# A change to a kernel

A Trainium2 kernel in raw Bass. Each change is traced through the code before it is run; then its result is given, and at the end why.

## The inputs

From the reference program:

~~~python
kernel_name = 'mk_adaln_d1_jaxref_r8_9ac680'
_drawn_inputs = setup_inputs
def setup_inputs(seed: int=0):
    np.random.seed(seed)
    _w = jnp.asarray
    def _L0_attn_setup():
        import jax, jax.numpy as jnp
        import numpy as np
        B, S, D = (1, 512, 128)
        H, W = (16, 64)
        HD = D // H
        key = jax.random.key(seed)
        k1, k2, k3 = jax.random.split(key, 3)
        x = jax.random.normal(k1, (B, S, D), dtype=jnp.float32)
        w_qkv = jax.random.normal(k2, (D, 3 * D), dtype=jnp.float32) * 0.02
        w_out = jax.random.normal(k3, (D, D), dtype=jnp.float32) * 0.02
        return {'x': x, 'w_qkv': w_qkv, 'w_out': w_out}
    _L0_attn_in = _L0_attn_setup()
    def _L0_ffn_setup():
        import jax, jax.numpy as jnp
        import numpy as np
        DIM = 128
        HID = 352
        E = 8
        TOPK = 2
        B, S = (4, 128)
        key = jax.random.key(seed)
        k_x, k_g, k1, k2, k3 = jax.random.split(key, 5)
        scale_d = 1.0 / np.sqrt(DIM)
        scale_h = 1.0 / np.sqrt(HID)
        return {'x': jax.random.normal(k_x, (B, S, DIM), dtype=jnp.float32), 'Wg': jax.random.normal(k_g, (E, DIM), dtype=jnp.float32) * scale_d, 'W1': jax.random.normal(k1, (E, HID, DIM), dtype=jnp.float32) * scale_d, 'W3': jax.random.normal(k3, (E, HID, DIM), dtype=jnp.float32) * scale_d, 'W2': jax.random.normal(k2, (E, DIM, HID), dtype=jnp.float32) * scale_h}
    _L0_ffn_in = _L0_ffn_setup()
    _L0_c = _w((lambda *s: np.random.randn(*s).astype(np.float32) * 0.05)(8, 128))
    _L0_wmod = _w((lambda *s: np.random.randn(*s).astype(np.float32) * 0.05)(128, 6 * 128) * 128 ** (-0.5))
    _d = {'L0_attn_x': _L0_attn_in['x'], 'L0_attn_w_qkv': _L0_attn_in['w_qkv'], 'L0_attn_w_out': _L0_attn_in['w_out'], 'L0_ffn_Wg': _L0_ffn_in['Wg'], 'L0_ffn_W1': _L0_ffn_in['W1'], 'L0_ffn_W3': _L0_ffn_in['W3'], 'L0_ffn_W2': _L0_ffn_in['W2'], 'L0_c': _L0_c, 'L0_wmod': _L0_wmod}
    _x0 = _d['L0_attn_x']
    _d['L0_attn_x'] = jax.random.normal(jax.random.fold_in(jax.random.key(seed), 1), (8, 256, 128), dtype=_x0.dtype)
    del _x0
    return _d
def setup_inputs(seed=0):
    import zlib
    import numpy as np
    out = dict(_drawn_inputs(seed))
    spreads = {}
    factors = {'L0_attn_w_qkv': 8.0, 'L0_attn_w_out': 8.0}
    for name, (base, spread) in spreads.items():
        noise = np.random.default_rng([zlib.crc32(name.encode()), seed]).standard_normal(out[name].shape)
        drawn = base * np.exp(spread * noise) if base else spread * noise
        out[name] = jnp.asarray(drawn.astype(out[name].dtype))
    for name, factor in factors.items():
        out[name] = (out[name] * factor).astype(out[name].dtype)
    return out
~~~

## The kernel

This version passes the check below. Parts that the changes do not touch are left out, as marked.

~~~python
from contextlib import ExitStack
import concourse.bass as bass
from concourse import mybir
F32 = mybir.dt.float32
BF16 = mybir.dt.bfloat16
I32 = mybir.dt.int32
U32 = mybir.dt.uint32
ALU = mybir.AluOpType
ACT = mybir.ActivationFunctionType
AX_X = mybir.AxisListType.X
P = 128
B, S, D = 8, 256, 128
H, W = 16, 64
HD = D // H
E, TOPK, HID = 8, 2, 352
EPS = 1e-5
NT = B * S // P
# ... lines 18 to 33 left out
LANE = 40
WIN = W + S
# ... lines 36 to 48 left out
N_CF = _columns(CF, [("ident", P), ("headmask", H), ("iota8", E), ("base8", E), ("tokid", 2 * NT),
                     ("padrow", PAY), ("half", NT)])
N_CR = _columns(CR, [("steps", E * NT), ("tri8", E * E), ("slot", N_LATE * E), ("region", E), ("fours", N_LATE // 4)])
N_CB = _columns(CB, [("ident", P), ("before", P), ("ones", P), ("region", E), ("late", 4 * W), ("none", 4 * W)])
CB_USED = CB["late"][0] + W
def build(nc, x, c_t, wqkv, wout, wmod, wg_t, we, cf, cr, cb, out):
# ... lines 55 to 57 left out
    with ExitStack() as ctx:
        def sb(name, shape, dt=F32):
            return ctx.enter_context(nc.sbuf_tensor(name, shape, dt))
        def sem(name):
            return ctx.enter_context(nc.semaphore(name))
        pairs = [ctx.enter_context(nc.psum_tensor(f"pair{i}", [P, 1024], F32)) for i in range(4)]
        bank = [pairs[i // 2][:, (i % 2) * 512:(i % 2) * 512 + 512] for i in range(8)]
        X, Y, Z = pairs[0], pairs[1], pairs[2]
        Z0, Z1, M0, M1 = bank[4], bank[5], bank[6], bank[7]
# ... lines 67 to 73 left out
        ct_sb = sb("ct_sb", [P, B])
        wqkv_sb = sb("wqkv_sb", [P, 3 * D])
        wout_sb = sb("wout_sb", [P, D])
        wmod_sb = sb("wmod_sb", [P, 6 * D])
        wg_sb = sb("wg_sb", [P, E])
        we_sb = sb("we_sb", [P, E * WE])
        silu_c = sb("silu_c", [P, B])
        warm = sb("warm", [P, 1])
# ... lines 82 to 87 stand in the diff
        quadmask = sb("quadmask", [P, 4])
        perm_o = sb("perm_o", [P, RCOLS])
        x_all = sb("x_all", [P, NT, D])
        stats = sb("stats", [P, NT, 6])
        mv = sb("mv", [P, NT * 2])
        veps = sb("veps", [P, NT])
        rstd = sb("rstd", [P, NT])
        normed = sb("normed", [P, 2, D])
        h_t = sb("h_t", [P, WIN])
        q_sb = sb("q_sb", [P, S])
        qm = [sb(f"qm{i}", [P, 4, S]) for i in range(2)]
        km = [sb(f"km{i}", [P, 4, WIN]) for i in range(2)]
        k_sb = [sb(f"k_sb{i}", [P, WIN]) for i in range(2)]
        v_lane = [sb(f"v_lane{i}", [P, 4 * H, LANE]) for i in range(2)]
# ... lines 102 to 111 left out
        veps2 = sb("veps2", [P, 2])
        rstd2 = sb("rstd2", [P, 2])
# ... lines 114 to 156 left out
        def cf_(name, rows=P):
            a, z = CF[name]
            return cf_sb[0:rows, a:z]
# ... lines 160 to 165 left out
        ident, ident_b, headmask = cf_("ident"), cb_("ident"), cf_("headmask")
        ones_b = cb_("ones")
        late = cb_sb[:, CB["late"][0]:CB["late"][0] + W]
# ... lines 169 to 172 left out
        def half(t, i):
            return t[64 * i:64 * i + 64]
        def mod(b, which):
            return mod_bc[:, (b * 4 + which) * D:(b * 4 + which + 1) * D]
        def x_tile(t):
# ... lines 178 to 183 stand in the diff
        ld_b = sem("ld_b")
        ld_o = sem("ld_o")
        ld_x = sem("ld_x")
        ld_e = sem("ld_e")
        mod_out = sem("mod_out")
        mod_in = sem("mod_in")
        silu_done = sem("silu_done")
        idle_ready = sem("idle_ready")
# ... lines 192 to 200 stand in the diff
        max_x = sem("max_x")
        max_y = sem("max_y")
        rest_ready = sem("rest_ready")
# ... lines 204 to 212 left out
        rstd_ready = sem("rstd_ready")
        normed_ready = sem("normed_ready")
# ... lines 215 to 218 left out
        k_copied = sem("k_copied")
        qm_ready = sem("qm_ready")
        km_pool = sem("km_pool")
        km_dve = sem("km_dve")
# ... lines 223 to 236 left out
        rstd2_ready = sem("rstd2_ready")
# ... lines 238 to 287 left out
        def finish_part(eng, i):
            part = slice(PART * i, PART * i + PART)
            gb = mod(i, 3).unsqueeze(1).to_broadcast([P, PART, D])
            eng.tensor_tensor(fin_b[:, part, :], fin_b[:, part, :], gb, ALU.mult).then_inc(gated_part[i], 1)
            eng.wait_ge(gated_part[i], 1)
            eng.tensor_tensor(fin_b[:, part, :], fin_b[:, part, :], x_all[:, part, :], ALU.add).then_inc(part_done[i], 1)
        def late_fours(eng):
# ... lines 295 to 301 stand in the diff
        ACT_PADS = (5, 6, 7)
        STAGES = (("x", 2), ("h", 1), ("t", 0), ("y", -1))
        LOOPED = N_FIRST - 3
# ... lines 305 to 315 left out
                step(n * 4 + (LOOPED + r), (LOOPED + r) % 4, [c for c, d in STAGES if d < 3 - r], lambda at: None)
        def after(s, n):
            return not isinstance(s, int) or s >= n
# ... lines 319 to 330 stand in the diff
            for r in range(2):
                sp.dma_start(wout_sb[64 * r:64 * r + 64, :], wv[r]).then_inc(ld_o, 16)
            sp.dma_start(wg_sb[:, :], wg_t).then_inc(ld_o, 16)
            sp.dma_start(cr_sb[:, :], cr).then_inc(ld_o, 16)
            sp.wait_ge(mod_done, 1)
            sp.dma_start(mod_rows, mod_s[:, :]).then_inc(mod_out, 16)
            sp.wait_ge(mod_out, 16)
            sp.dma_start(mod_bc[:, :], mod_rows.rearrange("b n -> (b n)").partition_broadcast(P)).then_inc(mod_in, 16)
            sp.dma_start(we_sb[:, :], we).then_inc(ld_e, 16)
            def load(s, r):
                if after(s, 4):
                    sp.wait_ge(xt_done, s - 3)
                    sp.wait_ge(ix_ready, s - 3)
                row = sp.value_load(table[0:1, bass.ds(s, 1)], min_val=0, max_val=N_ROWS - P)
                sp.dma_start(xt_in[r][:, :], routed[bass.ds(row, P), :]).then_inc(xt_loaded[r], 16)
            sp.wait_ge(table_ready, 1)
            for r in range(2):
                sp.wait_ge(scattered[r], 16 + 64 * ((COUNTED + 1 - r) // 2))
            for s in range(N_EARLY):
                load(s, s % 4)
            sp.wait_ge(table_ready, 2)
            for r in range(2):
                sp.wait_ge(scattered[r], 16 + 64 * ((B - r) // 2))
            sp_pads = [e for e in range(E) if e not in ACT_PADS]
            for s in range(N_EARLY, N_FIRST):
                load(s, s % 4)
                if s == N_EARLY:
                    sp.wait_ge(ends_ready, 1)
                if s - N_EARLY < len(sp_pads):
                    pad(sp, sp_pads[s - N_EARLY], padded[0])
            sp.wait_ge(table_ready, 3)
            sp.wait_ge(padded[0], 16 * len(sp_pads))
            sp.wait_ge(padded[1], 16 * len(ACT_PADS))
            for r in scattered:
                sp.wait_ge(r, 16 + 64 * (B // 2))
            n_fours = late_fours(sp)
            with sp.Fori(N_FIRST // 4, n_fours + N_FIRST // 4) as k:
                for r in range(4):
                    load(k * 4 + r, r)
            for r in range(4):
                sp.wait_ge(y_out[r], n_fours * 16 + 4 * N_FIRST)
            rv = ranked.rearrange("(t p k) d -> p t (k d)", k=TOPK, p=P)
            for i in range(PARTS):
                part = slice(PART * i, PART * (i + 1))
                sp.dma_start(fin_y[:, part, :, :].rearrange("p t k d -> p t (k d)"),
                             rv[:, part, :]).then_inc(fin_in[i], 16)
            ov = out.rearrange("b (a p) d -> p (b a) d", p=P)
            for i in range(PARTS):
                part = slice(PART * i, PART * (i + 1))
                sp.wait_ge(part_done[i], 1)
                sp.dma_start(ov[:, part, :], fin_b[:, part, :]).then_inc(fin_out, 16)
            sp.wait_ge(fin_out, 16 * PARTS)
        @block.tensor
        def _(pe):
            mm = pe.matmul
            def warm_up(n):
                for _ in range(n):
                    mm(bank[2], idle[:, 0:P], idle[:, :], start=True, stop=True)
            def norm_t(b, m):
                pe.wait_ge(normed_ready, b + 1)
                pe.transpose(m[:, 0:P], normed[:, 0, :], ident)
                pe.transpose(m[:, P:2 * P], normed[:, 1, :], ident).then_inc(nt_done, 1)
            def project_qk(b):
                pe.wait_ge(ht_ready, b + 1)
                mm(M0[:, 0:S], wqkv_sb[:, 0:D], h_t[:, W:WIN], start=True, stop=True)
                mm(M0[:, S:2 * S], wqkv_sb[:, D:2 * D], h_t[:, W:WIN], start=True, stop=True).then_inc(qk_done, 1)
            def project_v():
                for c in range(4):
                    last = mm(M1[:, c * P:(c + 1) * P], h_t[:, c * W:c * W + 2 * W], wqkv_sb[:, 2 * D:3 * D],
                              start=True, stop=True)
                last.then_inc(v_done, 1)
            def scores(g):
# ... lines 403 to 408 left out
                for n in range(2):
                    for a in range(2):
                        for i in range(2):
                            sv = S_BANKS[2 * i + n].rearrange("p (s k) -> p s k", s=4)
# ... lines 413 to 421 stand in the diff
                for a in range(2):
                    c = 2 * pair + a
                    for j in range(4):
                        last = mm(half(S_BANKS[j], a), group(q_sb, j)[:, c * W:c * W + W],
                                  group(km[par], j)[:, :, c * W:c * W + 2 * W], start=False, stop=True,
                                  skip_group_check=True)
                last.then_inc(s_done, 1)
            def neg_max_t(g):
                pe.wait_ge(nd_ready, g + 1)
                for quad in range(4):
                    last = mm(M1[:, quad * P:quad * P + P], nd_high[:, quad, :, :, 1].rearrange("p j i -> p (j i)"), ident_b, start=True, stop=True)
                last.then_inc(t_done, 1)
            def scores_t(g):
                b, pair = g // 2, g % 2
                par = b % 2
                pe.wait_ge(negt_ready, g + 1)
                if g + 1 < G:
                    pe.wait_ge(max_x, g + 2)
                if g >= 1:
                    pe.wait_ge(exp_x, g)
                    pe.wait_ge(exp_z, g)
                    pe.wait_ge(o_copied, g)
                if pair == 0 and b >= 2:
                    pe.wait_ge(h2t_copied, b - 1)
                if pair == 1 and b >= 1:
                    pe.wait_ge(ont_copied, b)
                if pair == 0:
                    pe.wait_ge(qm_ready, b + 1)
                for j in range(4):
                    mm(F_BANKS[j], group(ones_b, j), group(negt, j), start=True, stop=False, skip_group_check=True)
                for a in range(2):
                    c = 2 * pair + a
                    for j in range(4):
                        fv = F_BANKS[j].rearrange("p (s q) -> p s q", s=4)
                        mm(fv[:, :, a * W:(a + 1) * W], group(k_sb[par], j)[:, c * W:c * W + 2 * W],
                           group(qm[par], j)[:, :, c * W:(c + 1) * W], start=False, stop=False, skip_group_check=True)
                for n in range(2):
                    for i in range(2):
                        fv = F_BANKS[2 * i + n].rearrange("p (s q) -> p s q", s=8)
                        one = half(ident_b, i)[:, 64 * i:64 * i + 64].unsqueeze(1).to_broadcast([W, 8, W])
                        last = mm(half(fv, 1), half(late, i), one, start=False, stop=True, skip_group_check=True)
                last.then_inc(f_done, 1)
            def pv(g):
# ... lines 465 to 468 left out
                for quad in range(4):
                    for a in range(2):
                        c = 2 * pair + a
                        at = (quad // 2) * P + a * W
                        low = HD * (1 - quad % 2)
                        for j in range(4):
                            last = mm(group(Z0, j)[:, at:at + W], v_lane[par][:, c * H + 4 * j + quad, low:low + 32],
                                      pt[:, j, quad * P + a * W:quad * P + a * W + W], start=(quad == 0 and a == 0),
                                      stop=(quad % 2 == 1), skip_group_check=True)
                last.then_inc(pv_done, 1)
            def output_t(e):
# ... lines 480 to 482 left out
                for p in range(2):
                    for r in range(2):
                        at = (2 * p + r) * RCOLS
                        last = mm(M0[:, at:at + RCOLS], o_sb[:, p, r, :], perm_o[:, :], start=True, stop=True,
# ... lines 487 to 493 left out
            def out_project(e, m):
                pe.wait_ge(ont_copied, e + 1)
                pe.wait_ge(woutg_ready, e + 1)
                for p in range(2):
                    last = mm(m[:, p * D:(p + 1) * D], on_t[:, p, :], wout_g[:, :], start=True, stop=True,
# ... lines 499 to 506 left out
            def gate(e, m):
                pe.wait_ge(h2t_copied, e + 1)
                for p in range(2):
                    at = GATE_AT + p * E
                    last = mm(m[:, at:at + E], h2_t[:, p, :], wg_sb[:, :], start=True, stop=True,
                              skip_group_check=True)
                last.then_inc(gate_done, 1)
            def prefix(e, m):
                pe.wait_ge(hot_ready, e + 1)
                for p in range(2):
                    at = m[:, PREFIX_AT + p * E:PREFIX_AT + (p + 1) * E]
                    mm(at, cb_("before"), hot_b[:, p, :], start=True, stop=False, skip_group_check=True)
                    if p:
                        mm(at, ones_b, hot_b[:, 0, :], start=False, stop=False, skip_group_check=True)
                    last = mm(at, ones_b, hot_sum[:, :], start=False, stop=True, skip_group_check=True)
                last.then_inc(prefix_done, 1)
            def count(m):
                mm(m[:, 0:E], ones_b, hot_sum[:, :], start=True, stop=True).then_inc(count_done, 1)
            def period0(b):
                if 1 <= b < B:
                    scores(2 * b + 1)
                if b >= 2:
                    pe.wait_ge(exp_z, 2 * b)
                    h2_transpose(b - 2, Z1)
                if 1 <= b < B - 1:
                    project_qk(b + 1)
                if b >= 1:
# ... lines 534 to 541 stand in the diff
                    count(M1)
                if b + 1 < B:
                    pe.wait_ge(k_copied, b + 2)
# ... lines 545 to 555 left out
            def period1(b):
                if b == 0:
                    pe.wait_ge(max_y, 2)
                    warm_up(WARM[3])
                if b + 1 < B:
                    scores(2 * b + 2)
                if b >= 1:
                    pe.wait_ge(exp_z, 2 * b + 1)
                    on_transpose(b - 1, Z1)
# ... lines 565 to 570 left out
                scores_t(2 * b + 1)
# ... lines 572 to 580 left out
            warm_up(WARM[0])
            pe.wait_ge(ld_c, 32)
            pe.wait_ge(silu_done, 1)
# ... lines 584 to 591 stand in the diff
            pe.wait_ge(ld_w, 16)
            pe.wait_ge(ht_ready, 1)
# ... lines 594 to 609 stand in the diff
                period1(b)
            pe.wait_ge(ld_e, 16)
            pe.wait_ge(table_ready, 1)
# ... lines 613 to 616 left out
            def step(s, r, stages, aside):
                if "h" in stages:
                    n = (r + 1) % 2
                    pe.wait_ge(xt_copied, s + 2)
                    mm(H1_BANK[n][:, 0:HID], x_t[n][:, :], weights((r + 1) % 4, 0, HID), start=True,
                       stop=True).then_inc(h1_done, 1)
                    aside("mid")
                    mm(H3_BANK[n][:, 0:HID], x_t[n][:, :], weights((r + 1) % 4, HID, HID), start=True,
# ... lines 625 to 641 left out
                if "y" in stages:
# ... lines 643 to 646 left out
                    for k in range(KT):
                        last = mm(Y_BANK[:, 0:D], gated_t[n][:, k * P:(k + 1) * P],
# ... lines 649 to 690 left out
            def count_all(m):
                at = m[:, 0:E]
                mm(at, ones_b, hot_sum[:, :], start=True, stop=False, skip_group_check=True)
                mm(at, ones_b, hot_2[:, :], start=False, stop=True, skip_group_check=True).then_inc(count_done, 1)
# ... lines 695 to 700 stand in the diff
            def modulate(b, m):
                act.wait_ge(nt_done, b + 1)
                if b >= 1:
                    act.wait_ge(v_done, b)
                act.activation(h_t[:, W:WIN], m[:, 0:S], ACT.Identity, bias=mod_t[:, B + b:B + b + 1],
                               scale=mod_t[:, b:b + 1]).then_inc(ht_ready, 1)
            def copy_qk(b):
# ... lines 708 to 712 left out
                act.activation(q_sb[:, :], M0[:, 0:S], ACT.Copy, scale=float(HD) ** -0.5).then_inc(q_copied, 1)
                act.copy(k_to[:, 0:W], M0[:, S:S + 1].to_broadcast([P, W]))
                act.copy(k_to[:, W:WIN], M0[:, S:2 * S]).then_inc(k_copied, 1)
            def copy_v(b):
                act.wait_ge(v_done, b + 1)
                if b < 2:
                    act.wait_ge(lanes_zeroed, 3 * b + 3)
                act.copy(v_lane[b % 2][:, :, HD:2 * HD],
                         M1.rearrange("p (h e) -> p h e", e=HD)).then_inc(v_copied, 1)
            def exp_to(g, half):
                src, done = (X, exp_x) if half == 0 else (Z, exp_z)
                act.wait_ge(f_done, g + 1)
                act.activation(pt[:, 2 * half:2 * half + 2, :].rearrange("p j k -> p (j k)"), src[:, :],
                               ACT.Exp).then_inc(done, 1)
            def copy_neg_max(g):
                act.wait_ge(t_done, g + 1)
                act.copy(negt[:, :], M1).then_inc(negt_ready, 1)
            def copy_output(g):
# ... lines 731 to 733 left out
                act.copy(o_sb[:, g % 2, :, :].rearrange("p r q -> p (r q)"), Z0[:, 0:2 * P]).then_inc(o_copied, 1)
            def copy_on_t(e, m):
                act.wait_ge(ont_done, e + 1)
                act.copy(on_t[:, :, :].rearrange("p a d -> p (a d)"), m[:, 0:2 * P]).then_inc(ont_copied, 1)
            def copy_pay(e):
                act.wait_ge(h2_ready, e + 1)
                act.copy(pay[e % 2][:, :, 1, 0:D], pay[e % 2][:, :, 0, 0:D]).then_inc(pay_ready, 1)
            def copy_h2t(e, m):
                act.wait_ge(h2t_done, e + 1)
                act.copy(h2_t[:, :, :].rearrange("p a d -> p (a d)"), m[:, 0:2 * P]).then_inc(h2t_copied, 1)
            def period0(b):
                if b >= 2:
                    copy_h2t(b - 2, Z1)
                if b + 1 < B:
# ... lines 748 to 757 stand in the diff
                if b >= 1:
                    copy_on_t(b - 1, Z1)
                copy_output(2 * b)
# ... lines 761 to 770 left out
            act.wait_ge(zeroed, 1)
            act.wait_ge(ld_f, 16)
            modulate(0, M0)
# ... lines 774 to 779 stand in the diff
                period1(b)
            def silu_h1(s, r):
                n = (r + 1) % 2
# ... lines 783 to 786 left out
            def step(s, r, stages, aside):
# ... lines 788 to 790 left out
                if "x" in stages:
# ... lines 792 to 794 left out
                    act.copy(x_t[r % 2][:, :], XT_BANK[:, 0:P]).then_inc(xt_copied, 1)
                if "y" in stages:
# ... lines 797 to 800 left out
                    act.copy(y_sb[q][:, :], Y_BANK[:, 0:D]).then_inc(ye_copied, 1)
# ... lines 802 to 825 left out
            for i in range(PARTS):
                act.wait_ge(fin_in[i], 16)
                for t in range(PART * i, PART * (i + 1)):
                    last = act.activation(fin_b[:, t, :], fin_y[:, t, 1, :], ACT.Copy, scale=w_lo[:, t:t + 1])
                last.then_inc(weighted, 1)
        @block.vector
        def _(dve):
            links = [0]
            def link(ins):
                links[0] += 1
                ins.then_inc(dve_link, 1)
                dve.wait_ge(dve_link, links[0])
            dve.memset(idle[:, :], 0.0).then_inc(idle_ready, 1)
            dve.memset(h_t[:, 0:W], 0.0)
            dve.memset(nd[:, :, :, :].rearrange("p s j i -> p (s j i)"), 0.0)
# ... lines 841 to 846 stand in the diff
                link(last)
                for i in range(t, t + n):
                    last = dve.bn_aggr(mv[:, 2 * i:2 * i + 2], stats[:, i, :])
                link(last)
                dve.tensor_scalar(veps[:, t:t + n], mv[:, :].rearrange("p (t k) -> p t k", k=2)[:, t:t + n, 1],
                                  EPS, None, ALU.add).then_inc(var_ready, 1)
            def norm(b, group_n):
                dve.wait_ge(rstd_ready, group_n)
                if b >= 1:
                    dve.wait_ge(nt_done, b)
                for p in range(2):
                    t = b * 2 + p
                    last = dve.tensor_scalar(normed[:, p, :], x_tile(t), mv[:, 2 * t:2 * t + 1],
                                             rstd[:, t:t + 1], ALU.subtract, ALU.mult)
                last.then_inc(normed_ready, 1)
            def neg_max(g):
# ... lines 863 to 865 left out
                for half, (src, done) in enumerate(((X, max_x), (Y, max_y))):
                    dve.tensor_reduce(nd[:, :, 2 * half:2 * half + 2, 0].rearrange("p s j -> p j s"),
                                      src[:, :].rearrange("p (j s k) -> p j s k", j=2, s=4), AX_X, ALU.max,
                                      negate=True).then_inc(done, 1)
                dve.wait_ge(max_y, g + 1)
                dve.tensor_tensor(nd[:, :, :, 1], nd[:, :, :, 0], nd_high[:, :, :, 0, 1],
                                  ALU.subtract).then_inc(rest_ready, 1)
                dve.wait_ge(rest_ready, g + 1)
                dve.tensor_tensor(nd[:, :, :, 2], nd[:, :, :, 1], nd_high[:, :, :, 1, 1],
                                  ALU.subtract).then_inc(nd_ready, 1)
            def divide_output(e):
# ... lines 877 to 880 left out
                dve.tensor_tensor(o_n[:, :, :].rearrange("p a (r g d) -> p (a r) g d", r=2, g=8),
                                  rv[:, :, 0:64].rearrange("p x (g d) -> p x g d", g=8),
                                  rden[:, :, :].unsqueeze(3).to_broadcast([P, 4, 8, HD]),
                                  ALU.mult).then_inc(on_ready, 1)
            def add_residual(e, m):
                dve.wait_ge(y_done, e + 1)
                x2 = x_all[:, 2 * e:2 * e + 2, :]
                dve.tensor_tensor(x2, m[:, 0:2 * D].rearrange("p (a d) -> p a d", a=2), x2, ALU.add).then_inc(x2_ready, 1)
# ... lines 889 to 898 left out
            def variance_2(e):
                dve.wait_ge(mv2_ready, e + 1)
                dve.tensor_scalar(veps2[:, :], mv2[:, :, 1], EPS, None, ALU.add).then_inc(var2_ready, 1)
# ... lines 902 to 906 left out
            def modulate_2(e):
# ... lines 908 to 911 left out
                dve.wait_ge(rstd2_ready, e + 1)
# ... lines 913 to 919 left out
            def choose_experts(e, m):
# ... lines 921 to 933 left out
                dve.tensor_tensor(hot[:, :, :, :], ix8[:, :, 0:TOPK].unsqueeze(3).to_broadcast([P, 2, TOPK, E]),
                                  cf_("iota8").unsqueeze(1).unsqueeze(1).to_broadcast([P, 2, TOPK, E]),
                                  ALU.is_equal).then_inc(hot1_ready, 1)
                dve.wait_ge(hot1_ready, e + 1)
                dve.tensor_tensor(hot_b[:, :, :], hot[:, :, 0, :], hot[:, :, 1, :], ALU.add).then_inc(hot_ready, 1)
                dve.wait_ge(hot_ready, e + 1)
                dve.tensor_tensor(hot_2[:, :], hot_b[:, 0, :], hot_b[:, 1, :], ALU.add).then_inc(hot2_ready, 1)
            def place_rows(e, m):
                dve.wait_ge(prefix_done, e + 1)
                dve.tensor_tensor(junk[:, :, :, :], hot[:, :, :, :],
                                  m[:, PREFIX_AT:PREFIX_AT + 2 * E].rearrange("p (a e) -> p a e", a=2).unsqueeze(2)
                                  .to_broadcast([P, 2, TOPK, E]), ALU.mult).then_inc(junk_ready, 1)
            def choose_rows(e):
                dve.wait_ge(hot2_ready, e + 1)
                dve.tensor_tensor(hot_sum[:, :], hot_sum[:, :], hot_2[:, :], ALU.add)
                dve.wait_ge(junk_ready, e + 1)
                with nc.allow_low_precision(reason="one term of a sum is not zero, and whole"):
                    dve.tensor_reduce(row_u[e % 2][:, :], junk[:, :, :, :].rearrange("p a k e -> p (a k) e"), AX_X,
                                      ALU.add).then_inc(rows_ready, 1)
# ... lines 953 to 955 left out
            def table_tiles(n, part):
                dve.wait_ge(count_read, n)
                link(dve.scalar_tensor_tensor(out=n_e[:, :], in0=ends[:, :], scalar=float(part),
                                              in1=cf_("base8", 1), op0=ALU.subtract, op1=ALU.subtract))
                link(dve.tensor_tensor(cmp_e[:, :, :], n_e[:, :].unsqueeze(2).to_broadcast([1, E, NT]),
                                       cr_("steps").rearrange("p (e j) -> p e j", e=E), ALU.is_gt))
                link(dve.tensor_reduce(tiles_e[:, :], cmp_e[:, :, :], AX_X, ALU.add))
                if n > 1:
                    link(dve.tensor_tensor(tiles_e[:, :], tiles_e[:, :], used[:, 0:E], ALU.subtract))
            def table_sums(n):
                link(dve.tensor_tensor(cum_m[:, :, :], cr_("tri8").rearrange("p (e f) -> p e f", e=E),
                                       tiles_e[:, :].unsqueeze(1).to_broadcast([1, E, E]), ALU.mult))
                dve.tensor_tensor(jump[:, :], cr_("region") if n == 1 else hop[:, :], tiles_e[:, :], ALU.subtract)
                link(dve.tensor_reduce(cum_e[:, :], cum_m[:, :, :], AX_X, ALU.add))
            def table_passed(n):
                slots = cr_("slot").rearrange("p (s e) -> p s e", e=E)[:, 0:n, :]
                link(dve.tensor_tensor(ge[:, 0:n, :], slots, cum_e[:, :].unsqueeze(1).to_broadcast([1, n, E]), ALU.is_ge))
                dve.tensor_reduce(slot_e[:, 0:n], ge[:, 0:n, :], AX_X, ALU.add)
                link(dve.tensor_tensor(ge_t[:, 0:n, :], ge[:, 0:n, :], jump[:, :].unsqueeze(1).to_broadcast([1, n, E]),
                                       ALU.mult))
            def table_rows(n, first):
                link(dve.tensor_reduce(slot_t[:, 0:n], ge_t[:, 0:n, :], AX_X, ALU.add))
                dve.tensor_scalar(slot_e[:, 0:n], slot_e[:, 0:n], float(E - 1), None, ALU.min)
                slots = cr_("slot").rearrange("p (s e) -> p s e", e=E)[:, 0:n, 0]
                link(dve.scalar_tensor_tensor(out=slot_t[:, 0:n], in0=slot_t[:, 0:n], scalar=used[:, 0:1], in1=slots,
                                              op0=ALU.add, op1=ALU.add))
                dve.tensor_scalar(table[:, N_SLOTS + first:N_SLOTS + first + n], slot_e[:, 0:n], float(WE), None, ALU.mult)
                dve.tensor_scalar(table[:, first:first + n], slot_t[:, 0:n], float(E * REGION // P), float(P),
                                  ALU.min, ALU.mult).then_inc(table_ready, 1)
            def table_used(slots, first):
                link(dve.tensor_scalar(taken[:, 1:], cum_e[:, :], float(slots), None, ALU.min))
                to = used[:, 0:E] if first else n_e[:, :]
                link(dve.tensor_tensor(to, taken[:, 1:], taken[:, 0:E], ALU.subtract))
                if not first:
                    link(dve.tensor_tensor(used[:, 0:E], used[:, 0:E], n_e[:, :], ALU.add))
# ... lines 991 to 1024 stand in the diff
            dve.memset(used[:, :], 0.0)
            dve.wait_ge(ld_o, 64)
            dve.wait_ge(ld_x, 16)
            def period0(b):
# ... lines 1029 to 1034 left out
                if b >= 2:
                    choose_experts(b - 2, M0)
                if b == 0:
# ... lines 1038 to 1051 stand in the diff
                    table_passed(N_EARLY)
                    table_rows(N_EARLY, 0)
                if b >= 1:
                    add_residual(b - 1, M0)
                if b >= 2:
                    place_rows(b - 2, M0)
                if b >= 1:
# ... lines 1059 to 1064 stand in the diff
                    centre_2(b - 1)
                    modulate_2(b - 1)
            for b in range(B):
                period0(b)
                period1(b)
            def difference():
                dve.tensor_tensor(exd[:, :], top_v[:, :, 1], top_v[:, :, 0], ALU.subtract).then_inc(ex_ready, 1)
            def rank_weights():
                dve.wait_ge(ex_ready, 2)
                link(dve.tensor_scalar(exd[:, :], ex[:, :], 1.0, None, ALU.add))
                link(dve.reciprocal(w_hi[:, :], exd[:, :]))
                dve.tensor_tensor(w_lo[:, :], ex[:, :], w_hi[:, :], ALU.mult).then_inc(w_ready, 1)
            def aside(i, at):
# ... lines 1078 to 1124 left out
                if i == 10:
                    if at == "a":
                        table_passed(N_LATE)
                    if at == "c":
                        table_rows(N_LATE, N_FIRST)
                        link(dve.tensor_scalar(begun[:, :], cr_("fours"), cum_e[:, E - 1:E], None, ALU.is_lt))
                        dve.tensor_reduce(fours[:, :], begun[:, :], AX_X, ALU.add).then_inc(fours_counted, 1)
# ... lines 1132 to 1135 left out
            def step(s, r, stages, aside):
                aside("a")
                if "h" in stages:
# ... lines 1139 to 1143 left out
                    dve.tensor_tensor(gated[n][:, 0:HID], H3_BANK[n][:, 0:HID], act1[n][:, :],
                                      ALU.mult).then_inc(gated_ready, 1)
# ... lines 1146 to 1160 left out
            for i in range(PARTS):
                dve.wait_ge(weighted, i + 1)
                for t in range(PART * i, PART * (i + 1)):
                    last = dve.scalar_tensor_tensor(out=fin_b[:, t, :], in0=fin_y[:, t, 0, :], scalar=w_hi[:, t:t + 1],
                                                    in1=fin_b[:, t, :], op0=ALU.mult, op1=ALU.add)
# ... lines 1166 to 1168 left out
                    finish_part(dve, i)
        @block.gpsimd
        def _(pool):
# ... lines 1172 to 1188 stand in the diff
                pool.tensor_tensor(wout_g[:, :], wout_sb[:, :], mod(b, 0), ALU.mult).then_inc(woutg_ready, 1)
            def mask_q(b):
                pool.wait_ge(q_copied, b + 1)
                if b >= 2:
                    pool.wait_ge(f_done, 2 * b - 2)
                pool.tensor_tensor(qm[b % 2][:, :, :], q_sb[:, :].unsqueeze(1).to_broadcast([P, 4, S]),
                                   quadmask[:, :].unsqueeze(2).to_broadcast([P, 4, S]),
                                   ALU.mult).then_inc(qm_ready, 1)
            def mask_k(b):
                pool.wait_ge(k_copied, b + 1)
# ... lines 1199 to 1202 left out
                pool.tensor_tensor(km[b % 2][:, :, :], k_sb[b % 2][:, :].unsqueeze(1).to_broadcast([P, 4, WIN]),
                                   quadmask[:, :].unsqueeze(2).to_broadcast([P, 4, WIN]),
                                   ALU.mult).then_inc(km_pool, 1)
# ... lines 1206 to 1208 left out
            def scatter(e, p, k):
                at = bass.IndirectOffsetOnAxis(ap=row_u[e % 2][:, 2 * p + k:2 * p + k + 1], axis=0)
                pool.indirect_dma_start(routed[:, :], at, pay[e % 2][:, p, k, :], None).then_inc(scattered[e % 2], 16)
# ... lines 1212 to 1228 stand in the diff
                               cf_("padrow", W)).then_inc(scattered[p], 16)
            for b in range(B):
                if b + 1 < B:
                    mask_k(b + 1)
# ... lines 1233 to 1252 stand in the diff
            def store(s, q):
                pool.reg_add(slots, slots, 1)
                pool.wait_ge(ld_f, 16)
# ... lines 1256 to 1278 left out
def constants():
# ... lines 1280 to 1284 left out
    put("headmask", row // HD == np.arange(H))
# ... lines 1286 to 1289 left out
    put("half", -0.5)
# ... lines 1291 to 1303 left out
    late = np.where(np.arange(W) > row % W, MASKED, 0.0)
    put("late", np.repeat(late[:, None], 4, 1))
    put("none", np.full((P, 4 * W), MASKED))
# ... lines 1307 to 1329 left out
~~~

## The check

Each version is built for the chip and then run in the instruction-level simulator with its race detector on. The run must end, and the outputs must be finite and agree with the reference within bounds. A version can fail by a data race, a semaphore race, a deadlock, NaN or inf, wrong values, a read of memory that it has not written, or a refusal by the build. The simulator fills memory that was never written with NaN and refuses most reads of bytes that still belong to an earlier tile. The race detector takes semaphore waits and drains, with what follows from them, as order. Queue order serves between TensorE's matmuls and transposes, except in the row-tile case below; on another engine it does not order a compute instruction's write after an earlier compute instruction's read, whatever the distance. It also counts as data races, when nothing orders them, two engines on one PSUM bank and 32-partition quadrant, reads included; two matmuls from different row tiles of one tiling mode into one bank and quadrant; and two Pool instructions in which different Q7 cores both read or both write the same 16 partitions, the cores being counted from each operand's start partition. A wait on an engine's compute instruction covers its earlier compute instructions. Most reads of SBUF or PSUM bytes last written under another tensor's name are refused, padding included.

## Change 1, to the kernel above

~~~diff
--- before.py
+++ after.py
@@ -82,6 +82,8 @@
         idle = sb("idle", [P, 512], BF16)
         mod_t = sb("mod_t", [P, 2 * B])
         mod_s = sb("mod_s", [B, 4 * D])
+        mod_raw = sb("mod_raw", [B, 2, D])
+        half_c = sb("half_c", [P, 4])
         mod_a = sb("mod_a", [B, 2, D])
         mod_b = sb("mod_b", [B, 2, D])
         mod_bc = sb("mod_bc", [P, B * 4 * D])
@@ -178,6 +180,7 @@
             return x_all[:, t, :]
         ld_c = sem("ld_c")
         ld_x0 = sem("ld_x0")
+        ld_x1 = sem("ld_x1")
         ld_f = sem("ld_f")
         ld_w = sem("ld_w")
         ld_m = sem("ld_m")
@@ -192,9 +195,12 @@
         mod_t_mm = sem("mod_t_mm")
         mod_t_ready = sem("mod_t_ready")
         mod_mm = sem("mod_mm")
+        mod_copied = sem("mod_copied")
         mod_done = sem("mod_done")
+        half_ready = sem("half_ready")
         zeroed = sem("zeroed")
         lanes_zeroed = sem("lanes_zeroed")
+        lane_half = sem("lane_half")
         quad_ready = sem("quad_ready")
         perm_ready = sem("perm_ready")
         s_done = sem("s_done")
@@ -295,7 +301,7 @@
             eng.wait_ge(fours_ready, 1)
             return eng.value_load(table[0:1, 2 * N_SLOTS + E:2 * N_SLOTS + E + 1],
                                   min_val=(TOPK * TOKENS // P - N_FIRST) // 4, max_val=N_LATE // 4)
-        WARM = (8, 2, 1, 3)
+        WARM = (6, 2, 1, 3)
         def pad(eng, e, done):
             row = eng.value_load(table[0:1, 2 * N_SLOTS + e:2 * N_SLOTS + e + 1], min_val=0, max_val=N_ROWS - P)
             eng.dma_start(routed[bass.ds(row, P), :], cf_("padrow")).then_inc(done, 16)
@@ -319,12 +325,10 @@
         @block.sync
         def _(sp):
             xv = x.rearrange("b (a p) d -> p (b a) d", p=P)
-            sp.dma_start(x_all[:, 0:4, :], xv[:, 0:4, :]).then_inc(ld_x0, 16)
-            sp.dma_start(ct_sb[:, :], c_t).then_inc(ld_c, 16)
-            sp.dma_start(wmod_sb[:, 0:2 * D], wmod[:, 0:2 * D]).then_inc(ld_c, 16)
+            sp.dma_start(x_all[:, 0:2, :], xv[:, 0:2, :]).then_inc(ld_x0, 16)
+            sp.dma_start(x_all[:, 2:4, :], xv[:, 2:4, :]).then_inc(ld_x1, 16)
             sp.dma_start(cf_sb[:, :], cf).then_inc(ld_f, 16)
             sp.dma_start(wmod_sb[:, 2 * D:6 * D], wmod[:, 2 * D:6 * D]).then_inc(ld_m, 16)
-            sp.dma_start(wqkv_sb[:, :], wqkv).then_inc(ld_w, 16)
             sp.dma_start(cb_sb[:, :], cb[:, 0:CB_USED]).then_inc(ld_b, 16)
             sp.dma_start(x_all[:, 4:NT, :], xv[:, 4:NT, :]).then_inc(ld_x, 16)
             wv = wout.rearrange("(j r e) n -> r j e n", j=4, r=2)
@@ -413,9 +417,9 @@
                             mm(half(sv, a)[:, :, W:2 * W], half(ident_b, i)[:, 64 * i:64 * i + 64],
                                half(late, i).unsqueeze(1).to_broadcast([W, 4, W]), start=True, stop=False,
                                skip_group_check=True)
-                if g == 0:
+                if g < 2:
                     pe.wait_ge(q_copied, 1)
-                    pe.wait_ge(km_dve, 1)
+                    pe.wait_ge(km_dve, g + 1)
                 elif pair == 0:
                     pe.wait_ge(k_copied, b + 1)
                     pe.wait_ge(km_pool, b)
@@ -534,8 +538,10 @@
                     pv(2 * b - 1)
                 if b + 1 < B:
                     pe.wait_ge(negt_ready, 2 * b + 1)
+                    if b == 0:
+                        scores_t(0)
                     project_v()
-                if b < B:
+                if 1 <= b < B:
                     scores_t(2 * b)
                 if b == B - 1:
                     pe.wait_ge(rows_ready, COUNTED)
@@ -584,8 +590,6 @@
             mm(Z0[:, 0:B], wmod_sb[:, D:2 * D], silu_c[:, :], start=True, stop=True)
             mm(Z0[:, B:2 * B], wmod_sb[:, 0:D], silu_c[:, :], start=True, stop=True).then_inc(mod_t_mm, 1)
             warm_up(WARM[1])
-            pe.wait_ge(ld_m, 16)
-            mm(Z1[0:B, :], silu_c[:, :], wmod_sb[:, 2 * D:6 * D], start=True, stop=True).then_inc(mod_mm, 1)
             pe.wait_ge(ld_f, 16)
             norm_t(0, M0)
             warm_up(WARM[2])
@@ -594,16 +598,19 @@
             pe.wait_ge(mod_t_ready, 1)
             mm(Z0[:, 0:S], wqkv_sb[:, D:2 * D], h_t[:, W:WIN], start=True, stop=True).then_inc(kz_done, 1)
             project_qk(0)
-            project_v()
             pe.wait_ge(ld_b, 16)
             scores(0)
+            project_v()
+            pe.wait_ge(km_dve, 2)
             norm_t(1, Z0)
-            pe.wait_ge(k_copied, 1)
-            project_qk(1)
+            pe.wait_ge(ld_m, 16)
+            mm(Z1[0:B, :], silu_c[:, :], wmod_sb[:, 2 * D:6 * D], start=True, stop=True).then_inc(mod_mm, 1)
             scores(1)
             pe.wait_ge(v_copied, 1)
             neg_max_t(0)
-            pe.wait_ge(mod_done, 1)
+            pe.wait_ge(k_copied, 1)
+            project_qk(1)
+            pe.wait_ge(mod_copied, 1)
             pe.wait_ge(ld_o, 64)
             for b in range(B):
                 period0(b)
@@ -695,6 +702,9 @@
             over_slots(pe, step, aside)
         @block.scalar
         def _(act):
+            act.dma_start(ct_sb[:, :], c_t).then_inc(ld_c, 16)
+            act.dma_start(wmod_sb[:, 0:2 * D], wmod[:, 0:2 * D]).then_inc(ld_c, 16)
+            act.dma_start(wqkv_sb[:, :], wqkv).then_inc(ld_w, 16)
             act.wait_ge(ld_c, 32)
             act.activation(silu_c[:, :], ct_sb[:, :], ACT.Silu).then_inc(silu_done, 1)
             act.activation(warm[:, :], ct_sb[:, 0:1], ACT.Exp)
@@ -748,10 +758,12 @@
                     copy_qk(b + 1)
                 if b >= 1:
                     copy_output(2 * b - 1)
-                if b + 1 < B:
+                if 1 <= b < B - 1:
                     copy_v(b + 1)
                 if b < B:
                     exp_to(2 * b, 0)
+                    if b == 0:
+                        copy_v(1)
                     copy_neg_max(2 * b + 1)
                     exp_to(2 * b, 1)
             def period1(b):
@@ -774,6 +786,10 @@
             copy_qk(0)
             copy_v(0)
             modulate(1, Z0)
+            act.wait_ge(mod_mm, 1)
+            act.copy(mod_raw[:, :, :], Z1[0:B, :].rearrange("b (k d) -> b k d", k=4)[:, 0:4:3, :])
+            act.activation(mod_s[:, D:2 * D], Z1[0:B, 2 * D:3 * D], ACT.Copy, bias=1.0)
+            act.copy(mod_s[:, 2 * D:3 * D], Z1[0:B, D:2 * D]).then_inc(mod_copied, 1)
             copy_neg_max(0)
             for b in range(B):
                 period0(b)
@@ -841,6 +857,7 @@
             for i in range(2):
                 last = dve.memset(gated[i][:, HID:HIDP], 0.0)
             last.then_inc(zeroed, 1)
+            dve.memset(v_lane[1][:, 0:2 * H, :].rearrange("p h e -> p (h e)"), 0.0).then_inc(lane_half, 1)
             def norm_stats(t, n):
                 for i in range(t, t + n):
                     last = dve.bn_stats(stats[:, i, :], x_all[:, i, :])
@@ -991,34 +1008,27 @@
                 link(dve.tensor_tensor(hop[:, :], used[:, 1:], used[:, 0:E], ALU.subtract))
                 link(dve.tensor_tensor(hop[:, :], hop[:, :], cr_("region"), ALU.add))
             dve.wait_ge(ld_x0, 16)
-            norm_stats(0, 4)
-            dve.wait_ge(ld_f, 16)
-            dve.tensor_reduce(quadmask[:, :], headmask.rearrange("p (j s) -> p s j", s=4), AX_X,
-                              ALU.add).then_inc(quad_ready, 1)
+            norm_stats(0, 2)
             dve.wait_ge(mod_t_mm, 1)
             dve.tensor_scalar(mod_t[:, 0:B], Z0[:, 0:B], 1.0, None, ALU.add)
             dve.tensor_copy(mod_t[:, B:2 * B], Z0[:, B:2 * B]).then_inc(mod_t_ready, 1)
             norm(0, 1)
-            dve.wait_ge(mod_mm, 1)
-            gates = Z1[0:B, :].rearrange("b (k d) -> b k d", k=4)[:, 0:4:3, :]
-            mod_g = mod_s[:, :].rearrange("b (k d) -> b k d", k=4)[:, 0:4:3, :]
-            dve.tensor_scalar(mod_s[:, D:2 * D], Z1[0:B, 2 * D:3 * D], 1.0, None, ALU.add)
-            link(dve.tensor_scalar(mod_a[:, :, :], gates, -1.0, None, ALU.mult))
-            norm(1, 1)
-            dve.tensor_copy(mod_s[:, 2 * D:3 * D], Z1[0:B, D:2 * D])
-            link(dve.tensor_tensor(mod_b[:, :, :], mod_a[:, :, :], gates, ALU.max))
+            dve.wait_ge(ld_x1, 16)
+            norm_stats(2, 2)
+            dve.wait_ge(ld_f, 16)
+            dve.tensor_reduce(quadmask[:, :], headmask.rearrange("p (j s) -> p s j", s=4), AX_X,
+                              ALU.add).then_inc(quad_ready, 1)
             dve.wait_ge(quad_ready, 1)
             dve.wait_ge(kz_done, 1)
             dve.tensor_tensor(km[0][:, :, 0:W], Z0[:, 0:1].unsqueeze(1).to_broadcast([P, 4, W]),
                               quadmask[:, :].unsqueeze(2).to_broadcast([P, 4, W]), ALU.mult)
-            dve.tensor_tensor(km[0][:, :, W:WIN], Z0[:, 0:S].unsqueeze(1).to_broadcast([P, 4, S]),
-                              quadmask[:, :].unsqueeze(2).to_broadcast([P, 4, S]), ALU.mult).then_inc(km_dve, 1)
+            for c in range(2):
+                dve.tensor_tensor(km[0][:, :, W + c * P:W + (c + 1) * P],
+                                  Z0[:, c * P:(c + 1) * P].unsqueeze(1).to_broadcast([P, 4, P]),
+                                  quadmask[:, :].unsqueeze(2).to_broadcast([P, 4, P]), ALU.mult).then_inc(km_dve, 1)
+            norm(1, 2)
             dve.wait_ge(zeroed, 1)
             neg_max(0)
-            link(dve.tensor_scalar(mod_b[:, :, :], mod_b[:, :, :], 0.25, None, ALU.max))
-            link(dve.tensor_scalar(mod_a[:, :, :], gates, 0.0, 2.0, ALU.is_ge, ALU.mult))
-            dve.scalar_tensor_tensor(out=mod_g, in0=mod_a[:, :, :], scalar=-1.0, in1=mod_b[:, :, :], op0=ALU.add,
-                                     op1=ALU.mult).then_inc(mod_done, 1)
             dve.wait_ge(ld_b, 16)
             dve.tensor_copy(hot_sum[:, :], cb_("region"))
             dve.memset(taken[:, 0:1], 0.0)
@@ -1038,14 +1048,14 @@
                     norm_stats(4, 4)
                 if b == 1:
                     norm_stats(12, 4)
-                if b + 2 < B:
-                    norm(b + 2, 2 if b < 2 else 3 if b < 4 else 4)
+                if b >= 1 and b + 2 < B:
+                    norm(b + 2, 3 if b < 2 else 4 if b < 4 else 5)
             def period1(b):
                 if b + 1 < B:
                     neg_max(2 * b + 2)
                 if b == 0:
+                    norm(2, 3)
                     norm_stats(8, 4)
-                    dve.wait_ge(mod_in, 16)
                 if b == B - 1:
                     table_tiles(1, P - 1)
                     table_sums(1)
@@ -1059,6 +1069,8 @@
                     stats_2(b - 1)
                 if b >= 2:
                     choose_rows(b - 2)
+                if b == 1:
+                    dve.wait_ge(mod_in, 16)
                 if b >= 1:
                     aggregate_2(b - 1)
                     variance_2(b - 1)
@@ -1172,17 +1184,24 @@
             slots = counter(pool, "slots")
             def zero_lanes(i):
                 v = v_lane[i]
-                pool.memset(v[:, :, :].rearrange("p h e -> p (h e)"), 0.0).then_inc(lanes_zeroed, 1)
+                low = 2 * H * i
+                pool.memset(v[:, low:, :].rearrange("p h e -> p (h e)"), 0.0).then_inc(lanes_zeroed, 1)
+                if i == 0:
+                    mark_lanes(0)
+            def mark_lanes(i):
+                v = v_lane[i]
                 pool.wait_ge(lanes_zeroed, 3 * i + 1)
+                if i == 1:
+                    pool.wait_ge(lane_half, 1)
                 pool.memset(v[:, :, 3 * HD:4 * HD], 1.0).then_inc(lanes_zeroed, 1)
                 pool.wait_ge(lanes_zeroed, 3 * i + 2)
                 pool.memset(v[0:W, 0:H, 3 * HD:4 * HD], 0.0).then_inc(lanes_zeroed, 1)
             def inv_std(count, t, n):
                 pool.wait_ge(var_ready, count)
-                pool.tensor_tensor(rstd[:, t:t + n], veps[:, t:t + n], cf_("half")[:, 0:n], ALU.pow).then_inc(rstd_ready, 1)
+                pool.tensor_tensor(rstd[:, t:t + n], veps[:, t:t + n], half_c[:, 0:n], ALU.pow).then_inc(rstd_ready, 1)
             def inv_std2(e):
                 pool.wait_ge(var2_ready, e + 1)
-                pool.tensor_tensor(rstd2[:, :], veps2[:, :], cf_("half")[:, 0:2], ALU.pow).then_inc(rstd2_ready, 1)
+                pool.tensor_tensor(rstd2[:, :], veps2[:, :], half_c[:, 0:2], ALU.pow).then_inc(rstd2_ready, 1)
             def gate_wout(b):
                 if b >= 1:
                     pool.wait_ge(y_done, b)
@@ -1212,17 +1231,22 @@
             def scatter_tile(e, p):
                 for k in range(TOPK):
                     scatter(e, p, k)
+            pool.memset(half_c[:, :], -0.5).then_inc(half_ready, 1)
             zero_lanes(0)
+            pool.wait_ge(half_ready, 1)
+            inv_std(1, 0, 2)
+            pool.wait_ge(normed_ready, 1)
+            zero_lanes(1)
+            inv_std(2, 2, 2)
+            mark_lanes(1)
+            pool.wait_ge(quad_ready, 1)
+            pool.wait_ge(normed_ready, 2)
+            mask_q(0)
             pool.wait_ge(ld_f, 16)
-            inv_std(1, 0, 4)
             block4 = ident.rearrange("p (j k d) -> p j k d", j=4, k=4)
             pool.tensor_copy(perm_o[:, 0:64].rearrange("p (j k d) -> p j k d", j=4, k=2), block4[:, :, 0:2, :])
             pool.tensor_copy(perm_o[:, 64:RCOLS].rearrange("p (j k) -> p j k", j=4),
                              block4[:, :, 2:4, 0]).then_inc(perm_ready, 1)
-            pool.wait_ge(quad_ready, 1)
-            pool.wait_ge(normed_ready, 2)
-            zero_lanes(1)
-            mask_q(0)
             pool.wait_ge(ld_o, 64)
             for p in range(2):
                 pool.dma_start(routed[E * REGION + p * W:E * REGION + (p + 1) * W, :],
@@ -1233,20 +1257,23 @@
                 if b >= 3:
                     pool.wait_ge(pv_done, 2 * b)
                     scatter_tile(b - 3, 1)
+                if b == 1:
+                    pool.wait_ge(mod_in, 16)
+                    gate_wout(0)
                 if b + 1 < B:
                     mask_q(b + 1)
                 if b == 0:
-                    inv_std(2, 4, 4)
-                    inv_std(3, 8, 4)
-                    pool.wait_ge(mod_in, 16)
+                    inv_std(3, 4, 4)
+                    inv_std(4, 8, 4)
                 if b == 1:
-                    inv_std(4, 12, 4)
+                    inv_std(5, 12, 4)
                 if b >= 1:
                     inv_std2(b - 1)
                 if b >= 2:
                     rows_chosen(b - 2)
                     scatter_tile(b - 2, 0)
-                gate_wout(b)
+                if b >= 1:
+                    gate_wout(b)
             pool.wait_ge(pv_done, G)
             scatter_tile(B - 3, 1)
             inv_std2(B - 1)
~~~

### Trace

1. The hunks in order.
- Names: `mod_raw` [B,2,D], `half_c` [P,4]; semaphores `ld_x1`, `mod_copied`, `half_ready`, `lane_half`. `WARM[0]` 8 to 6.
- SP: x tiles 0-3 load in two halves; ct, wmod (first part) and wqkv loads move to ACT's queue.
- PE: `scores` waits `km_dve, g + 1` for g<2; `scores_t(0)` goes before `project_v`; the prologue is reordered and the gate matmul into Z1 comes later; wait `mod_done` becomes `mod_copied`.
- ACT: `copy_v(1)` moves inside the exps; copies from Z1 to `mod_raw` and `mod_s`.
- DVE: memset of half of `v_lane[1]`; statistics in 2+2 tiles; gate arithmetic removed; km[0] in three pieces; norm counts +1; `mod_in` wait moved.
- Pool: lane zeroing split, `half_c` exponent, `gate_wout(0)` moved to b==1, rstd counts +1.

2. Loads. `ld_c` gets two increments of 16 and is waited on at 32, the full total, so sharing it is harmless. `ld_w` still has its wait at 16. Tiles 0,1 are guarded by `ld_x0`, tiles 2,3 by `ld_x1` before `norm_stats(2, 2)`. Closed.

3. Variance counts. `var_ready` goes 1 (tiles 0-1), 2 (2-3), 3 (4-7), 4 (8-11), 5 (12-15). `norm(1, 2)` uses tiles 2,3: count 2. `norm(2, 3)` and `norm(3, 3)` use 4-7. b=2,3 wait 4 for tiles 8-11; b=4,5 wait 5 for 12-15. Pool issues `inv_std` 3, 4 at b=0 and 5 at b=1. Each agrees.

4. `half_c`: Pool writes 4 columns, and `pool.wait_ge(half_ready, 1)` precedes the first pow; n is at most 4. Closed.

5. Lanes. For i=0 `low` = 0, so the entire tile is cleared. For i=1 `low` = 32: Pool clears heads 32-63 and DVE heads 0-31 of 64. `mark_lanes(1)` waits `lanes_zeroed` 4 and `lane_half` 1 before writing ones over both. Counts end at 6, which `copy_v(1)` awaits as 3*1+3. No gap.

6. km[0]. `scores(0)` has c=0,1, reading columns 0 to 191. DVE's first increment follows columns 0:64 and 64:192, so 1 suffices, since a wait covers the engine's earlier instructions. `scores(1)` has c=2,3, reaching 320, and waits 2. Is Z0 overwritten while DVE reads it? `pe.wait_ge(km_dve, 2)` stands before `norm_t(1, Z0)`. Closed.

7. h_t and M1. `modulate(1, Z0)` waits `nt_done` 2 and `v_done` 1; `project_qk(0)` and `project_v(0)` are earlier on PE. `project_v(1)` writes M1 after `negt_ready` 1, when ACT has read M1. `neg_max_t(0)` waits `v_copied` 1 before its write. `project_qk(1)` waits `k_copied` 1 before M0, and through `project_qk` waits `ht_ready` 2, which covers ACT's read of Z0. Ordered.

8. Z1. The gate matmul raises `mod_mm`; ACT waits for it, reads Z1 three times and raises `mod_copied` on the last. PE waits `mod_copied, 1` before `period0(0)`, whose `scores_t(0)` may write the Z banks. `[:, 0:4:3, :]` selects planes 0 and 3, shape [8,2,128], matching `mod_raw`. Both operands are fp32, PSUM to SBUF on ScalarE, which the Trainium skill's "PSUM — Partial Sum Buffer" permits. Closed for order and space.

9. Early cycles. Pool's `inv_std(1)` needs only DVE's first statistics; DVE then waits `mod_t_mm` and `rstd_ready` 1, both reachable. Pool waits `normed_ready` 1, which follows. `norm(1, 2)` needs `nt_done` 1, issued before `kz_done`. PE's `scores_t(0)` waits `max_x` 2, from DVE's `neg_max(1)`, whose scores were already queued in the prologue. ACT's `exp_to(0, 0)` needs `f_done` 1, which comes before `project_v(1)`, and `copy_v(1)` comes after it. No cycle here.

10. Who consumes `mod_raw` now? The old gate was built by DVE: negation into `mod_a`, max into `mod_b`, then `scalar_tensor_tensor(out=mod_g, ...)` with `.then_inc(mod_done, 1)`. All of these are minus lines. On the plus side, `mod_raw` occurs only in its allocation and in ACT's `act.copy(mod_raw...)`. The new DVE lines in the prologue, `period0` and `period1` contain no gate arithmetic, and neither do the Pool lines. `mod_s` receives only columns D:3D; columns 0:D and 3D:4D get no printed writer.

11. What of `mod_done`? Its semaphore allocation stays. The only printed increment was the removed one. ACT's new last copy raises `mod_copied` instead, and PE's wait moved to that name. SP still has `sp.wait_ge(mod_done, 1)` before `sp.dma_start(mod_rows, mod_s[:, :])`. Some lines are left out, but they are unchanged, and no printed line there or in the diff gives another increment. The value therefore stays 0.

12. Follow SP: it stops at `mod_done` >= 1, behind the ld_o loads. `mod_out` and `mod_in` are never raised, and the `we_sb` load is never issued, so `ld_e` stays 0. Pool at b=1 waits `mod_in` 16 before `gate_wout(0)`, so `woutg_ready` stays 0, and DVE's `period1(1)` waits `mod_in` 16. PE's `out_project(0)` waits `woutg_ready` 1. Pool also never reaches `mask_q(2)`. Everything stops around b=1.

13. Could the unwritten `mod_s` columns show up first? Their only printed reader is the DMA behind the `mod_done` wait, so it is never issued. The NaN or unwritten read stays hidden behind the stall.

14. Weighing: the lane, km, Z0, Z1 and M1 orders all close. The certain fault on any schedule is SP's wait on `mod_done`, for which no printed increment is left. The expected outcome is that the run never ends, with SP held there and Pool held at `mod_in`.

Verdict before the run: it deadlocks (chance of passing: 3 in 100).

### Result

The version deadlocked.

~~~text
DeadlockException: Deadlock detected!
simulate(): machine quiescent with 20 timeline(s) still parked — deadlock:
  The program has branches, so an instruction said to be still to come may never run.
  Core 0: SP is stuck at I-63 (DMACopy, kernel.py:340): mod_done (Sem118) is 0 and must be >= 1. Nothing found on this core adds to it.
  Core 0: PL is stuck at I-5607 (TensorTensor, kernel.py:1208): mod_in (Sem111) is
~~~

## Trying a fix

Steps 10 to 12 found it: SP's I-63, the `mod_rows` DMA, needs `mod_done` 1 but reads 0, and the Pool line, cut after `mod_in`, is the `gate_wout` wait. A repair must write both gate planes from `mod_raw` and raise `mod_done`; DVE in `period1(0)` can, away from Z1.

~~~diff
--- before.py
+++ after.py
@@ -1056,4 +1056,12 @@
                 if b == 0:
                     norm(2, 3)
+                    dve.wait_ge(mod_copied, 1)
+                    mod_g = mod_s[:, :].rearrange("b (k d) -> b k d", k=4)[:, 0:4:3, :]
+                    link(dve.tensor_scalar(mod_a[:, :, :], mod_raw[:, :, :], -1.0, None, ALU.mult))
+                    link(dve.tensor_tensor(mod_b[:, :, :], mod_a[:, :, :], mod_raw[:, :, :], ALU.max))
+                    link(dve.tensor_scalar(mod_b[:, :, :], mod_b[:, :, :], 0.25, None, ALU.max))
+                    link(dve.tensor_scalar(mod_a[:, :, :], mod_raw[:, :, :], 0.0, 2.0, ALU.is_ge, ALU.mult))
+                    dve.scalar_tensor_tensor(out=mod_g, in0=mod_a[:, :, :], scalar=-1.0, in1=mod_b[:, :, :],
+                                             op0=ALU.add, op1=ALU.mult).then_inc(mod_done, 1)
                     norm_stats(8, 4)
                 if b == B - 1:
~~~

The wait on `mod_copied` covers all three ACT copies, so `mod_done` orders SP's DMA after every column of `mod_s`. The links order each reuse of `mod_a` and `mod_b`. ACT raises `mod_copied` in its prologue without needing `period1(0)`, so the wait adds no cycle, and `mod_in` is first awaited at b==1. No space is added. The main risk is a race or cycle in the reordered prologue or after `mod_in` that the stall hid. Chance of passing: 82 in 100.

The patched version passed the check.

The run confirms that, with both gate planes written and `mod_done` raised, SP gets past its wait and the outputs agree; the patched version was not run on a chip. The patch cures the fault, for data and signal both return. The gate arithmetic goes back to DVE, now in `period1(0)` and on `mod_raw` instead of Z1. The DVE prologue after `neg_max(0)`, where part of the removed arithmetic stood, may be another place; no run of it is shown.

## Why change 1 failed

The deciding rule comes from the code and the message: a wait whose only increment is removed never passes. Before the change, the closing gate instruction on DVE wrote the last columns and carried that increment, so one signal vouched for the data as well.

A chip would hang too: the sequencer waits on a semaphore that nothing raises, and the Trainium skill's page on debugging hangs lists unsatisfiable waits as a cause. Not run on a chip.

The trace in hindsight. The forecast of a deadlock was right. Step 11 decided it, and step 12 followed the stall to Pool's wait, as the message confirms.

Steps 10 and 11 drew on the absence of another writer or increment in left-out lines; the message settles this for `mod_done`. Step 9 placed `neg_max(1)` in lines not printed. Step 13's second fault, the unwritten columns of `mod_s`, was masked by the stall; the patched version writes them, so it does not have it. The lane, km and bank orders of steps 5 to 8 stand in the patched version as well, which passed.

To carry over. When a change removes or moves an increment, list every remaining wait on that semaphore and find the increment and the data writer that still serve each. A new buffer that is written but never read, as `mod_raw` is here, can point to the missing half.
